# A change to a kernel

A Trainium2 kernel in Tile for eight cores. Each change is traced through the code before it is run; then its result is given, and at the end why.

## The inputs

From the reference program:

~~~python
kernel_name = 'mk_adj_preln_d1_adj_r2_c4dc38'
_drawn_inputs = setup_float32
def setup_float32(seed: int=0):
    np.random.seed(seed)
    _w = jnp.asarray
    def _rec_inputs():
        import jax
        import jax.numpy as jnp
        _gk = jax.random.key(0)
        x = 7.22e-05 + 1 * jax.random.normal(jax.random.fold_in(_gk, 1), (64, 128, 128), jnp.float32)
        _w = (1.0 + jnp.arange(128, dtype=jnp.float32)) ** (-0.5)
        _w = _w / _w.mean()
        _pij = jnp.clip(0.0625 * _w[:, None] * _w[None, :], 0.0, 1.0)
        _a = jax.random.uniform(jax.random.fold_in(_gk, 2), (64, 128, 128)) < _pij
        _af = _a.astype(jnp.float32)
        adj = _af
        _nm = jnp.ones((64, 128), dtype=bool)
        nodemask = jnp.where(_nm, 1.0, 0.0).astype(jnp.float32)
        return (x, adj, nodemask)
    x, adj, nodemask = _rec_inputs()
    def _L0_gnn_setup():
        import jax, jax.numpy as jnp
        import numpy as np
        B, N, D, C, L = (64, 256, 128, 128, 5)
        EDGE_P = 0.02
        def _gru_cell(m, h, w_ih, w_hh, b_ih, b_hh):
            gi = m @ w_ih.T + b_ih
            gh = h @ w_hh.T + b_hh
            i_r, i_z, i_n = jnp.split(gi, 3, axis=-1)
            h_r, h_z, h_n = jnp.split(gh, 3, axis=-1)
            r = jax.nn.sigmoid(i_r + h_r)
            z = jax.nn.sigmoid(i_z + h_z)
            n = jnp.tanh(i_n + r * h_n)
            return (1.0 - z) * n + z * h
        key = jax.random.key(0)
        ks = jax.random.split(key, 8)
        x = jax.random.normal(ks[0], (B, N, D), dtype=jnp.float32)
        adj = (jax.random.uniform(ks[1], (B, N, N)) < EDGE_P).astype(jnp.float32)
        mask = jnp.ones((B, N), dtype=jnp.float32)
        s = 1.0 / np.sqrt(C).astype(np.float32)
        weight = jax.random.uniform(ks[2], (L, C, C), minval=-s, maxval=s, dtype=jnp.float32)
        w_ih = jax.random.uniform(ks[3], (3 * C, C), minval=-s, maxval=s, dtype=jnp.float32)
        w_hh = jax.random.uniform(ks[4], (3 * C, C), minval=-s, maxval=s, dtype=jnp.float32)
        b_ih = jax.random.uniform(ks[5], (3 * C,), minval=-s, maxval=s, dtype=jnp.float32)
        b_hh = jax.random.uniform(ks[6], (3 * C,), minval=-s, maxval=s, dtype=jnp.float32)
        return dict(x=x, adj=adj, mask=mask, weight=weight, w_ih=w_ih, w_hh=w_hh, b_ih=b_ih, b_hh=b_hh)
    _L0_gnn_all = _L0_gnn_setup()
    _L0_gnn_in = {k: v for k, v in _L0_gnn_all.items() if k in ('weight', 'w_ih', 'w_hh', 'b_ih', 'b_hh')}
    del _L0_gnn_all
    return {'x': x, 'adj': adj, 'nodemask': nodemask, 'L0_gnn_weight': _L0_gnn_in['weight'], 'L0_gnn_w_ih': _L0_gnn_in['w_ih'], 'L0_gnn_w_hh': _L0_gnn_in['w_hh'], 'L0_gnn_b_ih': _L0_gnn_in['b_ih'], 'L0_gnn_b_hh': _L0_gnn_in['b_hh']}
def setup_float32(seed=0):
    import zlib
    import numpy as np
    out = dict(_drawn_inputs(seed))
    spreads = {}
    factors = {}
    for name, (base, spread) in spreads.items():
        noise = np.random.default_rng([zlib.crc32(name.encode()), seed]).standard_normal(out[name].shape)
        drawn = base * np.exp(spread * noise) if base else spread * noise
        out[name] = jnp.asarray(drawn.astype(out[name].dtype))
    for name, factor in factors.items():
        out[name] = (out[name] * factor).astype(out[name].dtype)
    return out
def setup_inputs():
    return {k: jnp.asarray(v).astype(jnp.bfloat16) for k, v in setup_float32(0).items()}
~~~

## The kernel

This version passes the check below.

~~~python
import concourse.tile as tile
from concourse import mybir, masks
ACT = mybir.ActivationFunctionType
ALU = mybir.AluOpType
BF = mybir.dt.bfloat16
F32 = mybir.dt.float32
SH = ("core_a", "core_b", "hbm")
def input_shard_spec():
    return {"x": (SH, None, None), "adj": (SH, None, None), "nodemask": (SH, None)}
def kernel(tc, ins, outs):
    nc = tc.nc
    x, adj, mask = ins["x"], ins["adj"], ins["nodemask"]
    W, wih, whh = ins["L0_gnn_weight"], ins["L0_gnn_w_ih"], ins["L0_gnn_w_hh"]
    bih, bhh = ins["L0_gnn_b_ih"], ins["L0_gnn_b_hh"]
    out = outs[0]
    B, L, NG, GB = 8, 5, 4, 2
    C = GB * 128
    with (
        tc.sbuf_pool(name="const", bufs=1) as cp,
        tc.sbuf_pool(name="work", bufs=4) as wp,
        tc.psum_pool(name="ps", bufs=2) as pp,
    ):
        xt = cp.tile([128, B, 128], BF, name="xt")
        at = cp.tile([128, B, 128], BF, name="at")
        a01 = cp.tile([128, B, 128], BF, name="a01")
        wt = cp.tile([128, L, 128], BF, name="wt")
        wi = cp.tile([128, 3, 128], BF, name="wi")
        wh = cp.tile([128, 3, 128], BF, name="wh")
        wiT = cp.tile([128, 3, 128], BF, name="wiT")
        whT = cp.tile([128, 3, 128], BF, name="whT")
        sm = cp.tile([14, 128], BF, name="sm")
        smT = cp.tile([128, 14], F32, name="smT")
        brz = cp.tile([128, 2], F32, name="brz")
        ident = cp.tile([128, 128], BF, name="ident")
        ot = cp.tile([128, B, 128], BF, name="ot")
        every = cp.tile([128, 8, B * 128], BF, name="every")
        warm = cp.tile([128, 1], F32, name="warm")
        nc.sync.dma_start(out=xt[:], in_=x.rearrange("b j c -> j b c"))
        nc.scalar.dma_start(out=wh[:], in_=whh.rearrange("(g p) c -> p g c", p=128))
        nc.sync.dma_start(out=at[:], in_=adj.rearrange("b i j -> i b j"))
        nc.scalar.dma_start(out=wi[:], in_=wih.rearrange("(g p) c -> p g c", p=128))
        nc.gpsimd.dma_start(out=wt[:], in_=W.rearrange("l d e -> d l e"))
        nc.gpsimd.dma_start(out=sm[0:8, :], in_=mask[:, :])
        nc.gpsimd.dma_start(out=sm[8:11, :], in_=bih.rearrange("(g p) -> g p", p=128))
        nc.gpsimd.dma_start(out=sm[11:14, :], in_=bhh.rearrange("(g p) -> g p", p=128))
        nc.vector.memset(warm[:], 0.0)
        nc.scalar.activation(warm[:], warm[:], ACT.Sigmoid)
        masks.make_identity(nc, ident[:])
        for src, dst in ((wh, whT), (wi, wiT)):
            pt = pp.tile([128, 3, 128], BF, name="pt", tag="m")
            for g in range(3):
                nc.tensor.transpose(pt[:, g, :], src[:, g, :], ident[:])
            nc.scalar.copy(dst[:], pt[:])
        ptm = pp.tile([128, 14], BF, name="ptm", tag="a")
        nc.tensor.transpose(ptm[:], sm[:], ident[0:14, 0:14])
        nc.vector.tensor_copy(smT[:], ptm[:])
        nc.vector.tensor_add(brz[:], smT[:, 8:10], smT[:, 11:13])
        nc.vector.tensor_scalar(a01[:], at[:], 0.0, None, op0=ALU.not_equal)
        stats = cp.tile([128, B, 6], F32, name="stats")
        mv = cp.tile([128, B, 2], F32, name="mv")
        rstd = cp.tile([128, B], F32, name="rstd")
        ve = cp.tile([128, B], F32, name="ve")
        nhalf = cp.tile([128, B], F32, name="nhalf")
        nc.vector.memset(nhalf[:], -0.5)
        h0 = cp.tile([128, B, 128], BF, name="h0")
        hs = []
        for g in range(NG):
            for b in range(g * GB, (g + 1) * GB):
                nc.vector.bn_stats(stats[:, b, :], xt[:, b, :])
                nc.vector.bn_aggr(mv[:, b, :], stats[:, b, :])
            gs = slice(g * GB, (g + 1) * GB)
            nc.vector.tensor_scalar(ve[:, gs], mv[:, gs, 1], 1e-5, None, op0=ALU.add)
            nc.gpsimd.tensor_tensor(rstd[:, gs], ve[:, gs], nhalf[:, gs], op=ALU.pow)
            pt = pp.tile([128, GB, 128], BF, name="pt", tag="m")
            for k, b in enumerate(range(g * GB, (g + 1) * GB)):
                nc.vector.tensor_scalar(h0[:, b, :], xt[:, b, :], mv[:, b, 0:1], rstd[:, b : b + 1],
                                        op0=ALU.subtract, op1=ALU.mult)
                nc.tensor.transpose(pt[:, k, :], h0[:, b, :], ident[:])
            h = wp.tile([128, C], BF, name=f"h{g}", tag="h", bufs=8)
            nc.vector.tensor_scalar(h[:], pt[:].rearrange("p a b -> p (a b)"), 0.0, None, op0=ALU.max)
            hs.append(h)
        for l in range(L):
            for g in range(NG):
                h = hs[g]
                pm = pp.tile([128, C], F32, name="pm", tag="m")
                for k in range(GB):
                    nc.tensor.matmul(pm[:, k * 128 : (k + 1) * 128], h[:, k * 128 : (k + 1) * 128], wt[:, l, :],
                                     start=True, stop=True)
                m = wp.tile([128, C], BF, name="m")
                nc.vector.tensor_copy(m[:], pm[:])
                prz = pp.tile([128, 2, C], F32, name="prz", tag="rz")
                pn = pp.tile([128, 2, C], F32, name="pn", tag="n")
                pa = pp.tile([128, C], F32, name="pa", tag="a")
                for k in range(GB):
                    nc.tensor.matmul(pa[:, k * 128 : (k + 1) * 128], m[:, k * 128 : (k + 1) * 128],
                                     a01[:, g * GB + k, :], start=True, stop=True)
                a = wp.tile([128, C], BF, name="a")
                nc.vector.tensor_copy(a[:], pa[:])
                nc.tensor.matmul(prz[:, 0, :], whT[:, 0, :], h[:], start=True, stop=False)
                nc.tensor.matmul(prz[:, 0, :], wiT[:, 0, :], a[:], start=False, stop=True)
                nc.tensor.matmul(pn[:, 1, :], whT[:, 2, :], h[:], start=True, stop=True)
                nc.tensor.matmul(prz[:, 1, :], whT[:, 1, :], h[:], start=True, stop=False)
                nc.tensor.matmul(prz[:, 1, :], wiT[:, 1, :], a[:], start=False, stop=True)
                nc.tensor.matmul(pn[:, 0, :], wiT[:, 2, :], a[:], start=True, stop=True)
                r = wp.tile([128, C], BF, name="r")
                z = wp.tile([128, C], BF, name="z")
                n = wp.tile([128, C], BF, name="n")
                t = wp.tile([128, C], BF, name="t")
                nc.scalar.activation(r[:], prz[:, 0, :], ACT.Sigmoid, bias=brz[:, 0:1])
                nc.scalar.activation(z[:], prz[:, 1, :], ACT.Sigmoid, bias=brz[:, 1:2])
                nc.vector.scalar_tensor_tensor(t[:], pn[:, 1, :], smT[:, 13:14], r[:], op0=ALU.add, op1=ALU.mult)
                u = wp.tile([128, C], F32, name="u")
                nc.vector.tensor_add(u[:], pn[:, 0, :], t[:])
                nc.scalar.activation(n[:], u[:], ACT.Tanh, bias=smT[:, 10:11])
                d = wp.tile([128, C], BF, name="d")
                e = wp.tile([128, C], BF, name="e")
                nc.vector.tensor_sub(d[:], h[:], n[:])
                nc.vector.tensor_mul(e[:], z[:], d[:])
                h2 = wp.tile([128, C], BF, name=f"h{g}", tag="h", bufs=8)
                nc.vector.tensor_add(h2[:], n[:], e[:])
                hs[g] = h2
                if l == L - 1:
                    po = pp.tile([128, GB, 128], BF, name="po", tag="m")
                    for k in range(GB):
                        b = g * GB + k
                        nc.tensor.transpose(po[:, k, :], h2[:, k * 128 : (k + 1) * 128], ident[:])
                        nc.vector.scalar_tensor_tensor(ot[:, b, :], po[:, k, :], smT[:, b : b + 1], xt[:, b, :],
                                                       op0=ALU.mult, op1=ALU.add)
        otf = ot[:].rearrange("p b c -> p (b c)")
        with tc.collective(replica_groups=[list(range(8))], shared_outs=[every[:]], sems=1) as cc:
            (recv,) = cc.sems
            cc.remote_dma_broadcast_einops(every[:], otf, remote_sem=recv, repeat="R p f -> S p R f")
            cc.wait_inc(recv, 16, acquire=[every[:]])
        nc.sync.dma_start(out=out.rearrange("(r b) j c -> j (r b) c", r=8),
                          in_=every[:].rearrange("p r (b c) -> p (r b) c", c=128))
~~~

## The check

Each version is built for the chip and then run in the instruction-level simulator with its race detector on. The run must end, and the outputs must be finite and agree with the reference within bounds. A version can fail by a data race, a semaphore race, a deadlock, NaN or inf, wrong values, a read of memory that it has not written, or a refusal by the build. The simulator fills memory that was never written with NaN and refuses most reads of bytes that still belong to an earlier tile. Tile gives a tile its slot at its first write; tiles of one tag take their slots in the order in which the code first writes them, while other ready work may be reordered; a deadlock over slots is found when the kernel is built. The race detector takes semaphore waits and drains, with what follows from them, as order. Queue order serves between TensorE's matmuls and transposes, except in the row-tile case below; on another engine it does not order a compute instruction's write after an earlier compute instruction's read, whatever the distance. It also counts as data races, when nothing orders them, two engines on one PSUM bank and 32-partition quadrant, reads included; two matmuls from different row tiles of one tiling mode into one bank and quadrant; and two Pool instructions in which different Q7 cores both read or both write the same 16 partitions, the cores being counted from each operand's start partition. A wait on an engine's compute instruction covers its earlier compute instructions. Most reads of SBUF or PSUM bytes last written under another tensor's name are refused, padding included.

## Change 1, to the kernel above

~~~diff
--- before.py
+++ after.py
@@ -1,12 +1,19 @@
 import concourse.tile as tile
 from concourse import mybir, masks
+from concourse.libnrt import PhysicalAddress, ArmIdentity
+from concourse.kernels.custom_comms.operand import get_peer_info
 ACT = mybir.ActivationFunctionType
 ALU = mybir.AluOpType
 BF = mybir.dt.bfloat16
 F32 = mybir.dt.float32
+ENG = mybir.EngineType
 SH = ("core_a", "core_b", "hbm")
 def input_shard_spec():
     return {"x": (SH, None, None), "adj": (SH, None, None), "nodemask": (SH, None)}
+def chip_pas(arm):
+    base = arm.logical - arm.logical % 8
+    by_logical = {ArmIdentity(k, n=128).logical: ArmIdentity(k, n=128).pa for k in range(128)}
+    return [by_logical[base + r] for r in range(8)]
 def kernel(tc, ins, outs):
     nc = tc.nc
     x, adj, mask = ins["x"], ins["adj"], ins["nodemask"]
@@ -20,116 +27,139 @@
         tc.sbuf_pool(name="work", bufs=4) as wp,
         tc.psum_pool(name="ps", bufs=2) as pp,
     ):
-        xt = cp.tile([128, B, 128], BF, name="xt")
-        at = cp.tile([128, B, 128], BF, name="at")
-        a01 = cp.tile([128, B, 128], BF, name="a01")
-        wt = cp.tile([128, L, 128], BF, name="wt")
-        wi = cp.tile([128, 3, 128], BF, name="wi")
-        wh = cp.tile([128, 3, 128], BF, name="wh")
-        wiT = cp.tile([128, 3, 128], BF, name="wiT")
-        whT = cp.tile([128, 3, 128], BF, name="whT")
-        sm = cp.tile([14, 128], BF, name="sm")
-        smT = cp.tile([128, 14], F32, name="smT")
-        brz = cp.tile([128, 2], F32, name="brz")
-        ident = cp.tile([128, 128], BF, name="ident")
-        ot = cp.tile([128, B, 128], BF, name="ot")
-        every = cp.tile([128, 8, B * 128], BF, name="every")
-        warm = cp.tile([128, 1], F32, name="warm")
-        nc.sync.dma_start(out=xt[:], in_=x.rearrange("b j c -> j b c"))
-        nc.scalar.dma_start(out=wh[:], in_=whh.rearrange("(g p) c -> p g c", p=128))
-        nc.sync.dma_start(out=at[:], in_=adj.rearrange("b i j -> i b j"))
-        nc.scalar.dma_start(out=wi[:], in_=wih.rearrange("(g p) c -> p g c", p=128))
-        nc.gpsimd.dma_start(out=wt[:], in_=W.rearrange("l d e -> d l e"))
-        nc.gpsimd.dma_start(out=sm[0:8, :], in_=mask[:, :])
-        nc.gpsimd.dma_start(out=sm[8:11, :], in_=bih.rearrange("(g p) -> g p", p=128))
-        nc.gpsimd.dma_start(out=sm[11:14, :], in_=bhh.rearrange("(g p) -> g p", p=128))
-        nc.vector.memset(warm[:], 0.0)
-        nc.scalar.activation(warm[:], warm[:], ACT.Sigmoid)
-        masks.make_identity(nc, ident[:])
-        for src, dst in ((wh, whT), (wi, wiT)):
-            pt = pp.tile([128, 3, 128], BF, name="pt", tag="m")
-            for g in range(3):
-                nc.tensor.transpose(pt[:, g, :], src[:, g, :], ident[:])
-            nc.scalar.copy(dst[:], pt[:])
-        ptm = pp.tile([128, 14], BF, name="ptm", tag="a")
-        nc.tensor.transpose(ptm[:], sm[:], ident[0:14, 0:14])
-        nc.vector.tensor_copy(smT[:], ptm[:])
-        nc.vector.tensor_add(brz[:], smT[:, 8:10], smT[:, 11:13])
-        nc.vector.tensor_scalar(a01[:], at[:], 0.0, None, op0=ALU.not_equal)
-        stats = cp.tile([128, B, 6], F32, name="stats")
-        mv = cp.tile([128, B, 2], F32, name="mv")
-        rstd = cp.tile([128, B], F32, name="rstd")
-        ve = cp.tile([128, B], F32, name="ve")
-        nhalf = cp.tile([128, B], F32, name="nhalf")
-        nc.vector.memset(nhalf[:], -0.5)
-        h0 = cp.tile([128, B, 128], BF, name="h0")
-        hs = []
+        ev = [cp.tile([128, 7, C], BF, name=f"ev{g}") for g in range(NG)]
+        ot = [cp.tile([128, GB, 128], BF, name=f"ot{g}") for g in range(NG)]
+        with tc.collective(replica_groups=[list(range(8))], shared_outs=[e[:] for e in ev], sems=NG) as cc:
+            body(tc, nc, cc, cp, wp, pp, ev, ot, x, adj, mask, W, wih, whh, bih, bhh, out, B, L, NG, GB, C)
+def body(tc, nc, cc, cp, wp, pp, ev, ot, x, adj, mask, W, wih, whh, bih, bhh, out, B, L, NG, GB, C):
+    xt = cp.tile([128, B, 128], BF, name="xt")
+    xr = cp.tile([128, NG, GB, 128], BF, name="xr")
+    at = cp.tile([128, B, 128], BF, name="at")
+    a01 = cp.tile([128, B, 128], BF, name="a01")
+    wt = cp.tile([128, L, 128], BF, name="wt")
+    wi = cp.tile([128, 3, 128], BF, name="wi")
+    wh = cp.tile([128, 3, 128], BF, name="wh")
+    wiT = cp.tile([128, 3, 128], BF, name="wiT")
+    whT = cp.tile([128, 3, 128], BF, name="whT")
+    sm = cp.tile([14, 128], BF, name="sm")
+    smT = cp.tile([128, 14], F32, name="smT")
+    brz = cp.tile([128, 2], F32, name="brz")
+    ident = cp.tile([128, 128], BF, name="ident")
+    warm = cp.tile([128, 1], F32, name="warm")
+    wz = cp.tile([128, 512], BF, name="wz")
+    mk = cp.tile([128, NG, GB], BF, name="mk")
+    mkf = cp.tile([128, NG, GB], F32, name="mkf")
+    nc.sync.dma_start(out=xt[:, 0:2, :], in_=x[0:2].rearrange("b j c -> j b c"))
+    nc.scalar.dma_start(out=wh[:], in_=whh.rearrange("(g p) c -> p g c", p=128))
+    nc.sync.dma_start(out=xt[:, 2:8, :], in_=x[2:8].rearrange("b j c -> j b c"))
+    nc.scalar.dma_start(out=wi[:], in_=wih.rearrange("(g p) c -> p g c", p=128))
+    nc.sync.dma_start(out=at[:], in_=adj.rearrange("b i j -> i b j"))
+    nc.scalar.dma_start(out=wt[:], in_=W.rearrange("l d e -> d l e"))
+    nc.gpsimd.dma_start(out=sm[0:3, :], in_=bih.rearrange("(g p) -> g p", p=128))
+    nc.gpsimd.dma_start(out=sm[3:6, :], in_=bhh.rearrange("(g p) -> g p", p=128))
+    nc.sync.dma_start(out=xr[:], in_=x.rearrange("(n b) j c -> n (b j) c", n=NG).rearrange("n (p s) c -> p n s c", s=GB))
+    nc.sync.dma_start(out=mk[:], in_=mask.rearrange("(n b) j -> n (b j)", n=NG).rearrange("n (p s) -> p n s", s=GB))
+    nc.vector.memset(wz[:], 0.0)
+    nc.vector.memset(warm[:], 0.0)
+    nc.scalar.activation(warm[:], warm[:], ACT.Sigmoid)
+    masks.make_identity(nc, ident[:])
+    for i in range(7):
+        pw = pp.tile([128, 512], F32, name="pw", tag="ma")
+        nc.tensor.matmul(pw[:], wz[:, 0:128], wz[:], start=True, stop=True)
+    for src, dst in ((wh, whT), (wi, wiT)):
+        pt = pp.tile([128, 3, 128], BF, name="pt", tag="ma")
+        for g in range(3):
+            nc.tensor.transpose(pt[:, g, :], src[:, g, :], ident[:])
+        nc.scalar.copy(dst[:], pt[:])
+    ptm = pp.tile([128, 6], BF, name="ptm", tag="ma")
+    nc.tensor.transpose(ptm[:], sm[0:6, :], ident[0:6, 0:6])
+    nc.scalar.copy(smT[:, 0:6], ptm[:])
+    nc.gpsimd.tensor_add(brz[:], smT[:, 0:2], smT[:, 3:5])
+    nc.gpsimd.tensor_scalar(brz[:, 1:2], brz[:, 1:2], -1.0, None, op0=ALU.mult)
+    b_in, b_hn = smT[:, 2:3], smT[:, 5:6]
+    stats = cp.tile([128, B, 6], F32, name="stats")
+    mv = cp.tile([128, B, 2], F32, name="mv")
+    rstd = cp.tile([128, B], F32, name="rstd")
+    ve = cp.tile([128, B], F32, name="ve")
+    nhalf = cp.tile([128, B], F32, name="nhalf")
+    nc.gpsimd.memset(nhalf[:], -0.5)
+    h0 = cp.tile([128, B, 128], BF, name="h0")
+    hs = []
+    for g in range(NG):
+        for b in range(g * GB, (g + 1) * GB):
+            nc.vector.bn_stats(stats[:, b, :], xt[:, b, :])
+            nc.vector.bn_aggr(mv[:, b, :], stats[:, b, :])
+        gs = slice(g * GB, (g + 1) * GB)
+        nc.vector.tensor_scalar(ve[:, gs], mv[:, gs, 1], 1e-5, None, op0=ALU.add)
+        nc.gpsimd.tensor_tensor(rstd[:, gs], ve[:, gs], nhalf[:, gs], op=ALU.pow)
+        pt = pp.tile([128, GB, 128], BF, name="pt", tag="ma")
+        for k, b in enumerate(range(g * GB, (g + 1) * GB)):
+            nc.vector.tensor_scalar(h0[:, b, :], xt[:, b, :], mv[:, b, 0:1], rstd[:, b : b + 1],
+                                    op0=ALU.subtract, op1=ALU.mult)
+            nc.tensor.transpose(pt[:, k, :], h0[:, b, :], ident[:])
+        h = wp.tile([128, C], BF, name=f"h{g}", tag="h", bufs=10)
+        nc.vector.tensor_scalar(h[:], pt[:].rearrange("p a b -> p (a b)"), 0.0, None, op0=ALU.max)
+        hs.append(h)
+        nc.vector.tensor_scalar(a01[:, gs, :], at[:, gs, :], 0.0, None, op0=ALU.not_equal)
+    nc.gpsimd.tensor_copy(mkf[:], mk[:])
+    for l in range(L):
         for g in range(NG):
-            for b in range(g * GB, (g + 1) * GB):
-                nc.vector.bn_stats(stats[:, b, :], xt[:, b, :])
-                nc.vector.bn_aggr(mv[:, b, :], stats[:, b, :])
-            gs = slice(g * GB, (g + 1) * GB)
-            nc.vector.tensor_scalar(ve[:, gs], mv[:, gs, 1], 1e-5, None, op0=ALU.add)
-            nc.gpsimd.tensor_tensor(rstd[:, gs], ve[:, gs], nhalf[:, gs], op=ALU.pow)
-            pt = pp.tile([128, GB, 128], BF, name="pt", tag="m")
-            for k, b in enumerate(range(g * GB, (g + 1) * GB)):
-                nc.vector.tensor_scalar(h0[:, b, :], xt[:, b, :], mv[:, b, 0:1], rstd[:, b : b + 1],
-                                        op0=ALU.subtract, op1=ALU.mult)
-                nc.tensor.transpose(pt[:, k, :], h0[:, b, :], ident[:])
-            h = wp.tile([128, C], BF, name=f"h{g}", tag="h", bufs=8)
-            nc.vector.tensor_scalar(h[:], pt[:].rearrange("p a b -> p (a b)"), 0.0, None, op0=ALU.max)
-            hs.append(h)
-        for l in range(L):
-            for g in range(NG):
-                h = hs[g]
-                pm = pp.tile([128, C], F32, name="pm", tag="m")
-                for k in range(GB):
-                    nc.tensor.matmul(pm[:, k * 128 : (k + 1) * 128], h[:, k * 128 : (k + 1) * 128], wt[:, l, :],
-                                     start=True, stop=True)
-                m = wp.tile([128, C], BF, name="m")
-                nc.vector.tensor_copy(m[:], pm[:])
-                prz = pp.tile([128, 2, C], F32, name="prz", tag="rz")
-                pn = pp.tile([128, 2, C], F32, name="pn", tag="n")
-                pa = pp.tile([128, C], F32, name="pa", tag="a")
-                for k in range(GB):
-                    nc.tensor.matmul(pa[:, k * 128 : (k + 1) * 128], m[:, k * 128 : (k + 1) * 128],
-                                     a01[:, g * GB + k, :], start=True, stop=True)
-                a = wp.tile([128, C], BF, name="a")
-                nc.vector.tensor_copy(a[:], pa[:])
-                nc.tensor.matmul(prz[:, 0, :], whT[:, 0, :], h[:], start=True, stop=False)
-                nc.tensor.matmul(prz[:, 0, :], wiT[:, 0, :], a[:], start=False, stop=True)
-                nc.tensor.matmul(pn[:, 1, :], whT[:, 2, :], h[:], start=True, stop=True)
-                nc.tensor.matmul(prz[:, 1, :], whT[:, 1, :], h[:], start=True, stop=False)
-                nc.tensor.matmul(prz[:, 1, :], wiT[:, 1, :], a[:], start=False, stop=True)
-                nc.tensor.matmul(pn[:, 0, :], wiT[:, 2, :], a[:], start=True, stop=True)
-                r = wp.tile([128, C], BF, name="r")
-                z = wp.tile([128, C], BF, name="z")
-                n = wp.tile([128, C], BF, name="n")
-                t = wp.tile([128, C], BF, name="t")
-                nc.scalar.activation(r[:], prz[:, 0, :], ACT.Sigmoid, bias=brz[:, 0:1])
-                nc.scalar.activation(z[:], prz[:, 1, :], ACT.Sigmoid, bias=brz[:, 1:2])
-                nc.vector.scalar_tensor_tensor(t[:], pn[:, 1, :], smT[:, 13:14], r[:], op0=ALU.add, op1=ALU.mult)
-                u = wp.tile([128, C], F32, name="u")
-                nc.vector.tensor_add(u[:], pn[:, 0, :], t[:])
-                nc.scalar.activation(n[:], u[:], ACT.Tanh, bias=smT[:, 10:11])
-                d = wp.tile([128, C], BF, name="d")
-                e = wp.tile([128, C], BF, name="e")
-                nc.vector.tensor_sub(d[:], h[:], n[:])
-                nc.vector.tensor_mul(e[:], z[:], d[:])
-                h2 = wp.tile([128, C], BF, name=f"h{g}", tag="h", bufs=8)
-                nc.vector.tensor_add(h2[:], n[:], e[:])
-                hs[g] = h2
-                if l == L - 1:
-                    po = pp.tile([128, GB, 128], BF, name="po", tag="m")
-                    for k in range(GB):
-                        b = g * GB + k
-                        nc.tensor.transpose(po[:, k, :], h2[:, k * 128 : (k + 1) * 128], ident[:])
-                        nc.vector.scalar_tensor_tensor(ot[:, b, :], po[:, k, :], smT[:, b : b + 1], xt[:, b, :],
-                                                       op0=ALU.mult, op1=ALU.add)
-        otf = ot[:].rearrange("p b c -> p (b c)")
-        with tc.collective(replica_groups=[list(range(8))], shared_outs=[every[:]], sems=1) as cc:
-            (recv,) = cc.sems
-            cc.remote_dma_broadcast_einops(every[:], otf, remote_sem=recv, repeat="R p f -> S p R f")
-            cc.wait_inc(recv, 16, acquire=[every[:]])
-        nc.sync.dma_start(out=out.rearrange("(r b) j c -> j (r b) c", r=8),
-                          in_=every[:].rearrange("p r (b c) -> p (r b) c", c=128))
+            h = hs[g]
+            pm = pp.tile([128, C], F32, name="pm", tag="ma")
+            for k in range(GB):
+                nc.tensor.matmul(pm[:, k * 128 : (k + 1) * 128], h[:, k * 128 : (k + 1) * 128], wt[:, l, :],
+                                 start=True, stop=True)
+            m = wp.tile([128, C], BF, name="m")
+            nc.scalar.copy(m[:], pm[:])
+            pa = pp.tile([128, C], F32, name="pa", tag="ma")
+            for k in range(GB):
+                nc.tensor.matmul(pa[:, k * 128 : (k + 1) * 128], m[:, k * 128 : (k + 1) * 128],
+                                 a01[:, g * GB + k, :], start=True, stop=True)
+            a = wp.tile([128, C], BF, name="a")
+            nc.vector.tensor_copy(a[:], pa[:])
+            prh = pp.tile([128, 2, C], F32, name="prh", tag="rh", bufs=3)
+            pzi = pp.tile([128, 2, C], F32, name="pzi", tag="zi", bufs=3)
+            nc.tensor.matmul(prh[:, 0, :], whT[:, 0, :], h[:], start=True, stop=False)
+            nc.tensor.matmul(prh[:, 1, :], whT[:, 2, :], h[:], start=True, stop=True)
+            nc.tensor.matmul(prh[:, 0, :], wiT[:, 0, :], a[:], start=False, stop=True)
+            nc.tensor.matmul(pzi[:, 0, :], whT[:, 1, :], h[:], start=True, stop=False)
+            nc.tensor.matmul(pzi[:, 0, :], wiT[:, 1, :], a[:], start=False, stop=True)
+            nc.tensor.matmul(pzi[:, 1, :], wiT[:, 2, :], a[:], start=True, stop=False)
+            r = wp.tile([128, C], BF, name="r")
+            u = wp.tile([128, C], BF, name="u")
+            n = wp.tile([128, C], BF, name="n")
+            t = wp.tile([128, C], BF, name="t")
+            nc.scalar.activation(r[:], prh[:, 0, :], ACT.Sigmoid, bias=brz[:, 0:1])
+            nc.scalar.activation(u[:], pzi[:, 0, :], ACT.Sigmoid, bias=brz[:, 1:2], scale=-1.0)
+            nc.vector.scalar_tensor_tensor(t[:], prh[:, 1, :], b_hn, r[:], op0=ALU.add, op1=ALU.mult)
+            nc.tensor.matmul(pzi[:, 1, :], ident[:], t[:], start=False, stop=True)
+            w = wp.tile([128, C], BF, name="w")
+            nc.gpsimd.scalar_tensor_tensor(w[:], u[:], 1.0, h[:], op0=ALU.subtract, op1=ALU.mult)
+            nc.scalar.activation(n[:], pzi[:, 1, :], ACT.Tanh, bias=b_in)
+            v = wp.tile([128, C], BF, name="v")
+            nc.vector.tensor_mul(v[:], u[:], n[:])
+            h2 = wp.tile([128, C], BF, name=f"h{g}", tag="h", bufs=10)
+            nc.vector.tensor_sub(h2[:], v[:], w[:])
+            hs[g] = h2
+            if l == L - 1:
+                po = pp.tile([128, GB, 128], BF, name="po", tag="ma")
+                hv = h2[:].rearrange("c (p s) -> c s p", s=GB)
+                for s in range(GB):
+                    nc.tensor.transpose(po[:, s, :], hv[:, s, :], ident[:])
+                for s in range(GB):
+                    nc.vector.scalar_tensor_tensor(ot[g][:, s, :], po[:, s, :], mkf[:, g, s : s + 1], xr[:, g, s, :],
+                                                   op0=ALU.mult, op1=ALU.add)
+                otf = ot[g][:].rearrange("p s c -> p (s c)")
+                ov = out.rearrange("(r n b) j c -> n r (b j c)", r=8, n=NG)[g].rearrange("r (p f) -> p r f", p=128)
+                for arm in tc.SwitchCoreId([ENG.Pool, ENG.SP], n=128):
+                    pas = chip_pas(arm)
+                    me = arm.logical % 8
+                    if me == 0:
+                        total = sum(get_peer_info(pas[r], pas[0]).peer_dma_mask.bit_count() for r in range(1, 8))
+                        nc.sync.dma_start(out=ov[:, 0, :], in_=otf)
+                        cc.wait_inc(cc.sems[g], total, acquire=[ev[g][:]])
+                        nc.sync.dma_start(out=ov[:, 1:8, :], in_=ev[g][:])
+                    else:
+                        peer = get_peer_info(pas[me], pas[0])
+                        cc.remote_dma(ev[g][:, me - 1, :], otf, remote_sem=cc.sems[g], pid=peer.peer_pid,
+                                      routing_id=peer.peer_routing_id, dma_engine_mask=peer.peer_dma_mask)
~~~

### Trace

1. The diff, in order.
 - Imports, `ENG` and `chip_pas`: a table of the eight physical addresses of one chip.
 - The tiles `every` and `ot` become four `ev{g}` [128,7,256] and four `ot{g}` [128,2,128]. The collective now wraps the whole body, with `sems=NG`.
 - Loads: `x` is split in two, `wt` moves to the scalar queue, `sm` keeps only biases (rows 0:6), and `xr` and `mk` are new.
 - Seven warm-up matmuls on `wz`. PSUM tags become `ma` (2), `rh` (3) and `zi` (3).
 - `brz` moves to Pool and its second column is negated. `a01` is made per group, and tag `h` gets 10 slots.
 - Gates: `prz`/`pn` become `prh`/`pzi`; `u` is 1-z; `t` is added by an identity matmul; `w` is computed on Pool.
 - Output: strided transposes, `mkf`, and a gather to core 0 by `remote_dma` with one semaphore per group.

2. PSUM space. `pw` is 512 fp32, which is 2 KiB, one bank. `prh` and `pzi` are [128,2,256] fp32, also 2 KiB. `ma` takes 2 banks, `rh` 3 and `zi` 3, for 8 of 8. It fits exactly.
 SBUF is small: `ev` is 4 x 3584 = 14336 bytes per partition, less than the 16384 of the old `every`.

3. Slots of `ma`. Within one trip `pm` is written by TensorE and released after `nc.scalar.copy(m[:], pm[:])`. `pa` is released after `tensor_copy(a[:], pa[:])`. At l=4 `po` is released after its two vector reads. Each release needs only work whose inputs come earlier in the code, so two slots turn over.
 For `zi`, `pzi` lives until the Tanh, which needs `t`, which needs `r` from `prh` of the same trip. No later allocation of the tag is needed to free it. For `h`, group 0 at l=1 writes the ninth tile into the ninth slot. The eleventh (l=1, g=2) reuses the slot of g=0's initial tile, whose last readers were at l=0, g=0. No cycle appears.

4. Initialised bytes. `sm[0:3]` and `sm[3:6]` are both loaded, and the transpose reads `sm[0:6, :]`. `smT[:, 0:6]` is written; the readers take columns 0:2, 3:5, 2:3 and 5:6, all inside. `wz` is memset before the warm-up. `nhalf` is memset on Pool before the pow. `xt[:, 0:2]` and `xt[:, 2:8]` cover the eight batches.

5. Is the z algebra still right? `brz[:, 1:2]` becomes -(b_iz+b_hz). With `scale=-1.0`, `u` = sigmoid(-(pre+b)) = 1-z. `w` = (u-1)*h = -z*h. `v` = u*n. `h2` = v-w = (1-z)*n + z*h, which is the reference cell. The operands of `w` are SBUF tiles, so Pool may read them; the Pool bias operations touch only SBUF too.

6. The `prh` bank, first trip l=0, g=0. Columns 0..255 are r and columns 256..511 are h_n, in one 2 KiB bank over four quadrants. The order on TensorE is:
 `matmul(prh[:, 0, :], whT[:, 0, :], h[:], start=True, stop=False)`,
 `matmul(prh[:, 1, :], whT[:, 2, :], h[:], start=True, stop=True)`,
 `matmul(prh[:, 0, :], wiT[:, 0, :], a[:], start=False, stop=True)`.
 Does the middle start disturb the open group? The Trainium skill on PSUM says that a starting matmul clears the written bits of the whole 2 KiB bank over the quadrants it writes, whichever columns it addresses.
 After the first matmul, bits 0..255 are set. The second clears 0..511, then sets 256..511. The third does not start a group and finds bits 0..255 clear, so it overwrites. Columns 0..255 end as W_ir·a alone, and W_hr·h is lost. The matmuls write one bank, and PSUM writes land in issue order, so no schedule that keeps code order rescues the sum.
 Could reordering do so? No: the three write one bank of one tile, and Tile keeps such TensorE instructions in code order on the queue. The same happens in a middle trip (l=2, g=1) and the last (l=4, g=3), since each opens with the same three lines.

7. The same question for `pzi`. Column half 0 gets start, then accumulate, and is complete when `pzi[:, 1, :]` starts. That start clears bits 0..255, but nothing accumulates there again, and the data stays for `u`'s read. Half 1 then has its bits set, and `matmul(pzi[:, 1, :], ident[:], t[:], start=False, stop=True)` adds t. That pair is sound. The scalar read of `pzi[:, 0, :]` and the later matmul share a bank, which Tile's bank tracking serialises.

8. How far off is r? Weights lie in ±0.088, standard deviation 0.051. Initial `h` is relu of a normalised row, norm about sqrt(64)=8, so the lost term has standard deviation near 0.4. The sigmoid slope is at most 0.25, moving r by about 0.1. h_n is about 0.4 too, so the tanh input moves by about 0.04 and `h2` by about 0.02, in each of five layers, with far larger tails over a million outputs. bf16 rounding is several times smaller. Everything stays finite, since sigmoid and tanh bound it.

9. Output layout. `xr` has partition p, slot s, holding flat row 2p+s of the group's 256. `hv[:, s, :]` picks columns 2p+s, so the transpose puts that row on partition p. `mk` uses the same split, and `ov` writes 256 contiguous values per partition as (s c). They agree. `po` transposes write two-byte elements with unit-step output of even length, so pairs stay aligned.

10. The gather. Core 0 takes its own tile by `ov[:, 0, :]`, waits for `total` on `cc.sems[g]`, then reads `ev[g]`. Cores 1..7 each write slot `me - 1`, 0 to 6, all distinct. `total` sums the engine-mask bits from `get_peer_info(pas[r], pas[0])`, and the senders use the same call for their masks. Each group has its own semaphore with one wait for the full sum, so no intermediate count is relied on. Only core 0 writes `out`; how the check reads the other cores' `out` is not in the printed lines. The helper bodies are not printed either.

11. Weighing. Spaces, slots, layout and semaphores closed in steps 2 to 5, 9 and 10. The certain fault is step 6: the recurrent part of the reset gate is dropped in all twenty trips. The run should end with finite numbers that differ from the reference. The remaining doubt is whether the bounds are loose enough for step 8's drift, and the core-0-only output. The forecast is wrong values.

Verdict before the run: it gives wrong values (chance of passing: 10 in 100).

### Result

The version was refused by the build.

~~~text
ValueError: I-268: Engine Pool is invalid for TensorScalarPtr instruction. Must be DVE. A scalar_tensor_tensor runs only on the Vector engine (DVE), and the compiler refuses the program. Use nc.vector.scalar_tensor_tensor
~~~

## Trying a fix

The message says that Pool cannot run a TensorScalarPtr instruction and that a scalar_tensor_tensor runs only on DVE. Change 1 added `nc.gpsimd.scalar_tensor_tensor(w[:], u[:], 1.0, h[:], ...)`; step 5 checked only where its operands lie. It is the only printed scalar_tensor_tensor on Pool; those for `t` and `ot` are on Vector. The repair can keep w = (u-1)*h as one instruction on an engine that has it, so `nc.vector` replaces `nc.gpsimd`. The refusal also hid the fault of step 6: the starting h_n matmul clears the bank's written bits between the two r matmuls. Issuing h_n first leaves its finished data in place, and no start then falls inside the open r group, so both products are summed.

~~~diff
--- before.py
+++ after.py
@@ -120,6 +120,6 @@
             prh = pp.tile([128, 2, C], F32, name="prh", tag="rh", bufs=3)
             pzi = pp.tile([128, 2, C], F32, name="pzi", tag="zi", bufs=3)
+            nc.tensor.matmul(prh[:, 1, :], whT[:, 2, :], h[:], start=True, stop=True)
             nc.tensor.matmul(prh[:, 0, :], whT[:, 0, :], h[:], start=True, stop=False)
-            nc.tensor.matmul(prh[:, 1, :], whT[:, 2, :], h[:], start=True, stop=True)
             nc.tensor.matmul(prh[:, 0, :], wiT[:, 0, :], a[:], start=False, stop=True)
             nc.tensor.matmul(pzi[:, 0, :], whT[:, 1, :], h[:], start=True, stop=False)
@@ -135,5 +135,5 @@
             nc.tensor.matmul(pzi[:, 1, :], ident[:], t[:], start=False, stop=True)
             w = wp.tile([128, C], BF, name="w")
-            nc.gpsimd.scalar_tensor_tensor(w[:], u[:], 1.0, h[:], op0=ALU.subtract, op1=ALU.mult)
+            nc.vector.scalar_tensor_tensor(w[:], u[:], 1.0, h[:], op0=ALU.subtract, op1=ALU.mult)
             nc.scalar.activation(n[:], pzi[:, 1, :], ACT.Tanh, bias=b_in)
             v = wp.tile([128, C], BF, name="v")
~~~

Vector takes the refused instruction with the same SBUF operands, and the swapped pair keeps both products of r. No tile, slot or bank is added; `w` depends only on `u` and `h`, so no wait cycle arises. What remains is the part that the refusal kept from running: the masks and counts of the gather, whose helpers are not printed, and an output written on core 0 alone. These weigh more than the patched lines; a pass is somewhat likelier than not. Chance of passing: 70 in 100.

The patched version was refused by the build.

~~~text
ValueError: After the barrier signal I-112 (kernel.py:32), a core can reach the end of the program without waiting for the barrier (by arm 4 of any switch_core_id). On that path, issue one of the tc.collective's transfers or signals, or call its wait_entry_barrier.
~~~

### A second try, on top of the first

The Pool refusal is gone, so the first patch cured it, and a fault that it hid now shows; whether the swap for step 6 gives right values is still untested. I-112 and kernel.py:32 belong to the collective's entry signal, and arm 4 to the switches over core ids. In each of the four groups, a core with `me == 0` only copies locally and announces a count by `cc.wait_inc`, which executes nothing. It issues no transfer, so nothing on its path waits for the entry barrier; arm 4 is likely such an arm. The other seven ranks send by `cc.remote_dma`. Change 1 brought this in by replacing the broadcast that every core issued. Core 0's path needs `wait_entry_barrier`, likely over the four `ev` buffers. Group 0's switch comes first, so one call there serves.

~~~diff
--- before.py
+++ after.py
@@ -156,4 +156,6 @@
                     me = arm.logical % 8
                     if me == 0:
+                        if g == 0:
+                            cc.wait_entry_barrier(synchronizes=[e[:] for e in ev])
                         total = sum(get_peer_info(pas[r], pas[0]).peer_dma_mask.bit_count() for r in range(1, 8))
                         nc.sync.dma_start(out=ov[:, 0, :], in_=otf)
~~~

Each receiving arm now waits for the barrier once, and each sending arm has its transfers, so every path meets the demand. All eight cores signal on entry before any reaches the switch, so the new wait depends on nothing that comes later. The risks are what the argument `synchronizes` may name, the call's place in only the first of four switches, and the gather's counts, which have not run yet. A pass remains somewhat likelier than not. Chance of passing: 64 in 100.

The patched version passed the check.

The patched version passed; it was not run on a chip. The patch cures both refusals for the check. It moves `w` from Pool to Vector, giving up that part of the change; a `tensor_scalar` followed by a `tensor_mul` might keep `w` on Pool. The matmul swap was not tested alone. "arm 4 is likely such an arm" and "likely over the four `ev` buffers" remain guesses, as does "All eight cores signal on entry before any reaches the switch", which no printed line shows.

## Why change 1 failed

Two rules of the build decide the case, and both come from its messages. A `scalar_tensor_tensor` runs only on the Vector engine, so shapes, dtypes and SBUF operands do not matter. Before the change every such call was on `nc.vector`.

The second refusal was hidden by the first. Once a collective has signalled its entry barrier, each core's path must wait for that barrier, through a transfer, a signal or `wait_entry_barrier`. A `wait_inc` does not serve. Before the change every core issued the same broadcast, so no path lacked a transfer.

On a chip. The build refuses this version, so no program exists and nothing reaches a chip.

The trace in hindsight. Step 5 went wrong. It closed `w` with "The operands of `w` are SBUF tiles, so Pool may read them", which checks memory and takes for granted that Pool has the opcode. The kernel before the change issues each `scalar_tensor_tensor` from `nc.vector`, and this line is the first on `nc.gpsimd`. That raises the question; the answer is the builder's rule.

Step 10 checked slots and counts but not whether each arm takes part in the entry barrier; the arm with `me == 0` has no transfer. Its open point about the other cores' `out` did not stop the patched version from passing.

Step 6 found a separate fault that the first refused build did not reach: `prh[:, 1, :]` with `start=True` between the two matmuls of `prh[:, 0, :]`. By the Trainium skill's PSUM page it drops W_hr·h. The patched version issues `prh[:, 1, :]` first; how far the old order moves the values was not run. Step 11 set a value fault first without settling that the program builds. Its forecast of a run that ends with wrong values was false, and so was its claim that steps 2 to 5, 9 and 10 had closed everything else.

To carry over. When a change moves an instruction to Pool, check that the opcode itself is allowed there as well as that its operands avoid PSUM; `scalar_tensor_tensor` is refused off the Vector engine. When a change splits a collective by core, check that every core's path through the arms, after the barrier signal, has a transfer, a signal or a `wait_entry_barrier` of that collective. One on the path is enough: the patched version calls it only in group 0's arms. Settle such build refusals before ranking faults in values.
